# A change to a kernel

A Trainium2 kernel in raw Bass. Each change is traced through the code before it is run; then its result is given, and at the end why.

## The inputs

From the reference program:

~~~python
kernel_name = 'mk_adaln_d1_jaxref_r8_c4fe39'
~~~

The reference program's inputs, by name, type and shape:

~~~text
L0_attn_x: float32 [4, 256, 256]
L0_attn_wq: float32 [256, 2048]
L0_attn_wk: float32 [256, 512]
L0_attn_wv: float32 [256, 512]
L0_attn_wo: float32 [2048, 256]
L0_ffn_gate_w: float32 [64, 256]
L0_ffn_w_gate: float32 [64, 256, 176]
L0_ffn_w_up: float32 [64, 256, 176]
L0_ffn_w_down: float32 [64, 176, 256]
L0_ffn_sw_gate: float32 [256, 352]
L0_ffn_sw_up: float32 [256, 352]
L0_ffn_sw_down: float32 [352, 256]
L0_c: float32 [4, 256]
L0_wmod: float32 [256, 1536]
~~~

## The kernel

This version passes the check below. Parts that the changes do not touch are left out, as marked.

~~~python
from contextlib import ExitStack
import concourse.bass as bass
from concourse import mybir
from concourse.alu_op_type import AluOpType as ALU
ACT = mybir.ActivationFunctionType
F32 = mybir.dt.float32
F32R = mybir.dt.float32r
BF16 = mybir.dt.bfloat16
U32 = mybir.dt.uint32
AX_X = mybir.AxisListType.X
P = 128
BATCH, SEQ, D = 4, 256, 256
HEADS, KV_HEADS, HD = 16, 4, 128
GROUP = HEADS // KV_HEADS
EXPERTS, TOPK, CAP = 64, 6, 32
INTER, SHARED = 176, 352
T = BATCH * SEQ
TT = T // P
DC = D // P
BT = SEQ // P
EPS = 1e-5
PER = P // CAP
GROUPS = EXPERTS // PER
IA, IB = 96, 80
SM = [128, 128, 96]
RING = 6
ROW_BUFS = 3
ROW = D + EXPERTS
PEELED = GROUPS % RING
ROUNDS = GROUPS // RING
BIG = 3.0e38
PASSES = [(0, 0), (0, 1), (1, 0)]
CHUNK = 1024
CH_K, CH_V, CH_Q, CH_O = 0, 2, [1, 3, 4, 5], [6, 7, 8, 9]
CHUNKS = 10
POOL_OUT = [1, 2]
LOW_POOL = 3
PJ_ROPE = [0, 1, 2, 3, 6, 7, 8, 9, 10, 11]
PJ_V = [4, 5]
PJ_MIX = [(12, 13), (14, 15), (16, 17), (18, 19)]
PJ_USES = 20
WORK_SCORE = [0, 1, 2, 3, 4, 5, 9, 10, 11, 15, 16, 17]
WORK_TRANS = [6, 7, 8, 12, 13, 14, 18, 19, 20, 21, 22, 23]
WORK_USES = 24
IN_LOOP = ["h_t", "logits", "gu0", "gu1", "key_t", "gu2", "down"]
AT_END = ["h_t", "logits", "key_t", "tok_t", "down"]
POST_USES = len(IN_LOOP)
def need(eng, sem, value):
    if not isinstance(value, int) or value > 0:
        eng.wait_ge(sem, value)
def alone(eng, passed):
    eng.sem_inc(passed)
class Steps:
    def __init__(self, eng, sem, base):
        self.eng, self.sem, self.base, self.n = eng, sem, base, 0
    def done(self, ins):
        self.n += 1
        ins.then_inc(self.sem, 1)
    def wait(self):
        self.eng.wait_ge(self.sem, self.base + self.n)
def bass_adaln_attention_moe(nc, x, c_t, wmod, wq, wk, wv, wo, gate_t, w_gate, w_up, w_down_a, w_down_b,
                             sw_gate, sw_up, sw_down, rope, masks, small, iota_row, out):
    ctx = ExitStack()
    with ctx:
        def sb(name, shape, dt=F32):
            return ctx.enter_context(nc.sbuf_tensor(name, shape, dt))
        def sem(name):
            return ctx.enter_context(nc.semaphore(name))
        bank = [ctx.enter_context(nc.psum_tensor(f"bank{i}", [P, 512], F32)) for i in range(8)]
        pj, work, wo_bank, post = bank[0:2], bank[2:6], bank[6], bank[7]
        acc, gt_bank, ht_bank, gu_bank, y_bank = bank[0:4], bank[4], bank[5], bank[6], bank[7]
        end_bank = bank[4:7]
        SLOT = 2 * PER * DC * INTER + 2 * PER * D
        with nc.sbuf_tensor("weights", [P, CHUNKS * 2 * CHUNK], F32R) as weights:
            pass
        slots = sb("slots", [P, CHUNKS * 2 * CHUNK])
        wmod_at = CH_O[0] * 2 * CHUNK
        wmod_s = slots[:, wmod_at:wmod_at + 3072].rearrange("p (c n) -> p c n", c=DC)
        def chunk(k):
            return weights[:, k * 2 * CHUNK:(k + 1) * 2 * CHUNK].rearrange("p (r n) -> p r n", r=2)
        def by_feature(k):
            return chunk(k).rearrange("p r (c n) -> p r c n", c=DC)
        def slot(u):
            mem, at = ((slots, 0), (slots, SLOT), (area, LATE + SLOT), (slots, 2 * SLOT), (slots, 3 * SLOT),
                       (area, LATE))[u]
            base = mem[:, at:at + SLOT]
            n = PER * DC * INTER
            gu = base[:, 0:2 * n].rearrange("p (m j c i) -> p m j c i", m=2, j=PER, c=DC)
            wa = base[0:IA, 2 * n:2 * n + PER * D].rearrange("p (j d) -> p j d", j=PER)
            wb = base[0:IB, 2 * n + PER * D:SLOT].rearrange("p (j d) -> p j d", j=PER)
            return gu, wa, wb
        LATE = 4320
# ... lines 93 to 125 left out
        ident = sb("ident", [P, P])
# ... lines 127 to 130 left out
        small_s = sb("small_s", [P, TT + PER])
        rank = small_s[:, 0:TT]
        quad = small_s[:, TT:TT + PER]
        row_s = sb("row_s", [P, BT, ROW])
        xn_s = row_s[:, :, 0:D]
        h_t = sb("h_t", [P, DC, SEQ])
        modr_s = mod_s[0:BATCH, :]
        modq_s = h_t[0:BATCH]
        tail_s = sb("tail_s", [P, 2 * CHUNK])
        stage = [tail_s[:, i * CHUNK:(i + 1) * CHUNK] for i in range(2)]
        sh_s = tail_s[:, 0:3 * SEQ].rearrange("p (m s) -> p m s", m=3)
        eg_s = tail_s[:, 3 * SEQ:5 * SEQ].rearrange("p (m s) -> p m s", m=2)
        tg_s = tail_s[:, 5 * SEQ:6 * SEQ]
        tmp_s = tail_s[:, 6 * SEQ:8 * SEQ].rearrange("p (t d) -> p t d", t=BT)
        out_tmp = tail_s[:].rearrange("p (b t d) -> p b t d", b=BATCH, t=BT)
        cand = [sb(f"cand{i}", [EXPERTS, CAP + SEQ]) for i in range(2)]
        ct_s = sb("ct_s", [P, DC, BATCH])
# ... lines 148 to 167 left out
        tok_f = sb("tok_f", [P, GROUPS])
        tok_i = sb("tok_i", [P, GROUPS], U32)
        w_slot = sb("w_slot", [P, 2])
        zero_s = sb("zero_s", [P, 512], BF16)
        mod_d = nc.dram_tensor("mod_d", (BATCH, 4 * D), F32, kind="Internal").ap()
        rows_d = nc.dram_tensor("rows_d", (T, ROW), F32, kind="Internal").ap()
        in_c, in_x0, in_x, in_mod_t, in_mod, in_small = (sem("in_c"), sem("in_x0"), sem("in_x"), sem("in_mod_t"),
                                                         sem("in_mod"), sem("in_small"))
        in_rope, in_mask, in_tail = sem("in_rope"), sem("in_mask"), sem("in_tail")
        in_stage = [sem("in_stage0"), sem("in_stage1")]
        w_hi_ready, w_lo_pool, w_lo_dve, h_hi_ready = (sem("w_hi_ready"), sem("w_lo_pool"), sem("w_lo_dve"),
                                                       sem("h_hi_ready"))
        mix_hi0, mix_hi1 = sem("mix_hi0"), sem("mix_hi1")
        in_iota, in_gb, in_modrow = sem("in_iota"), sem("in_gb"), sem("in_modrow")
        in_gu = [sem(f"in_gu{u}") for u in range(RING)]
        in_wd = [sem(f"in_wd{u}") for u in range(RING)]
        mod_stored, row_stored, out_stored = sem("mod_stored"), sem("row_stored"), sem("out_stored")
        ce_ready, silu_c, mod_mm, modt_mm, mod_rows, modt_ready = (
            sem("ce_ready"), sem("silu_c"), sem("mod_mm"), sem("modt_mm"), sem("mod_rows"), sem("modt_ready"))
# ... lines 187 to 215 left out
        POST_STEPS, EXP_STEPS = 20, 2
        def pj_release(b, n):
            if n in PJ_ROPE:
                return swap_done, 10 * b + PJ_ROPE.index(n) + 1
            if n in PJ_V:
                return v_out, 2 * b + PJ_V.index(n) + 1
            g = [n in m for m in PJ_MIX].index(True)
            return (mix_out0, 4 * b + g + 1) if PJ_MIX[g][0] == n else (mix_out1, 4 * b + g + 1)
        def work_release(b, n):
            if n < 0:
                return work_release(b - 1, n + WORK_USES)
            if n in WORK_SCORE:
                return exp_done, 12 * b + WORK_SCORE.index(n) + 1
            g, i = divmod(WORK_TRANS.index(n), 3)
            return (trans_out0, 4 * b + g + 1) if i == 0 else (trans_out12, 8 * b + 2 * g + i)
        def heads_of(r):
            return k_s[:, 2 * r:2 * r + 2] if r < 2 else q_s[:, (r // 2 - 1) % 2, 2 * (r % 2):2 * (r % 2) + 2]
        def split(k):
            return (w_lo_pool, k + 1) if k < LOW_POOL else (w_lo_dve, k + 1 - LOW_POOL)
        def roped(b, r):
            return (rope_first, 4 * b + r + 1) if r < 4 else (rope_rest, 6 * b + r - 3)
        def gathered(g):
            return 16 * (g // ROW_BUFS + 1)
        block = ctx.enter_context(nc.Block())
        @block.sync
        def _(sp):
            wmod_d = wmod.rearrange("(c p) n -> p c n", p=P)
            x_d = x.rearrange("b (t p) d -> p (b t) d", p=P)
            sp.dma_start(x_s[:, 0:BT, :], x_d[:, 0:BT, :]).then_inc(in_x0, 16)
            sp.dma_start(ct_s[:], c_t.rearrange("(c p) b -> p c b", p=P)).then_inc(in_c, 16)
            sp.dma_start(small_s[:], small).then_inc(in_small, 16)
            sp.dma_start(ident[:], masks[:, 2, :]).then_inc(in_small, 16)
            sp.dma_start(wmod_s[:, :, 0:2 * D], wmod_d[:, :, 0:2 * D]).then_inc(in_mod_t, 16)
            def load_chunk(k):
                if k >= 2:
                    sp.wait_ge(*split(k - 2))
                if k in CH_O:
                    g, n = CH_O.index(k), GROUP * HD
                    src, parts = wo[g * n:(g + 1) * n, :].rearrange("(h p) n -> p h n", p=P), GROUP
                elif k in CH_Q:
                    g, n = CH_Q.index(k), GROUP * HD
                    src, parts = wq.rearrange("(c p) n -> p c n", p=P)[:, :, g * n:(g + 1) * n], DC
                else:
                    src, parts = (wk if k == CH_K else wv).rearrange("(c p) n -> p c n", p=P), DC
                sp.dma_start(stage[k % 2].rearrange("p (c n) -> p c n", c=parts), src).then_inc(in_stage[k % 2], 16)
            load_chunk(0)
            sp.dma_start(rope_s, rope).then_inc(in_rope, 16)
            load_chunk(1)
            sp.dma_start(mask_in, masks).then_inc(in_mask, 16)
            load_chunk(2)
            sp.dma_start(wmod_s[:, :, 2 * D:], wmod_d[:, :, 2 * D:]).then_inc(in_mod, 16)
            sp.dma_start(x_s[:, BT:, :], x_d[:, BT:, :]).then_inc(in_x, 16)
            for k in range(3, CH_O[0]):
                load_chunk(k)
            sp.dma_start(gate_s[:], gate_t.rearrange("(c p) n -> p c n", p=P)).then_inc(in_tail, 16)
            sp.dma_start(swg_s[:], sw_gate.rearrange("(c p) n -> p c n", p=P)).then_inc(in_tail, 16)
            sp.dma_start(swu_s[:], sw_up.rearrange("(c p) n -> p c n", p=P)).then_inc(in_tail, 16)
            sp.dma_start(swd_s[:, 0:2, :], sw_down[0:256, :].rearrange("(m p) n -> p m n", p=P)).then_inc(in_tail, 16)
            sp.dma_start(swd_s[0:SM[2], 2, :], sw_down[256:SHARED, :]).then_inc(in_tail, 16)
            def load_gate_up(u, g):
                gu, wa, wb = slot(u)
                for m, w in enumerate((w_gate, w_up)):
                    sp.dma_start(gu[:, m].rearrange("p j c i -> p (j c i)"),
                                 w[bass.ds(g, 1)].rearrange("g p n -> (g p) n")).then_inc(in_gu[u], 16)
            def load_down(u, g):
                gu, wa, wb = slot(u)
                sp.dma_start(wa.rearrange("p j d -> p (j d)"),
                             w_down_a[bass.ds(g, 1)].rearrange("g p n -> (g p) n")).then_inc(in_wd[u], 16)
                sp.dma_start(wb.rearrange("p j d -> p (j d)"),
                             w_down_b[bass.ds(g, 1)].rearrange("g p n -> (g p) n")).then_inc(in_wd[u], 16)
            def load_slot(u, g):
                load_gate_up(u, g)
                load_down(u, g)
            sp.wait_ge(mod_mm, 2)
            load_chunk(CH_O[0])
            sp.wait_ge(mod_rows, 4)
            sp.dma_start(mod_d, modr_s).then_inc(mod_stored, 16)
            for k in CH_O[1:]:
                load_chunk(k)
            sp.wait_ge(mod_stored, 16)
            sp.dma_start(mod_s[:], mod_d[0, :].partition_broadcast(P)).then_inc(in_modrow, 16)
            def row_step(b):
                sp.wait_ge(score_ready, b)
                row = bass.ds((b - 1) * SEQ, SEQ)
                sp.dma_start(rows_d[row, :].rearrange("(t p) n -> p t n", p=P), row_s[:]).then_inc(row_stored, 16)
                sp.wait_ge(row_stored, 16 * b)
                if isinstance(b, int):
                    sp.wait_ge(pj_full, PJ_USES * b + PJ_ROPE[-1] + 1)
                    load_slot(0, 0)
                    load_slot(1, 1)
                    sp.wait_ge(*roped(b, 9))
                    load_slot(2, 2)
                    sp.wait_ge(wo_full, KV_HEADS * b + 2)
                    load_slot(3, 3)
                sp.wait_ge(post_done, b)
                sp.dma_start(mod_s[:], mod_d[bass.ds(b, 1), :].rearrange("b n -> (b n)").partition_broadcast(P))\
                  .then_inc(in_modrow, 16)
# ... lines 313 to 333 left out
        def _(pool):
            nc.gpsimd.memset(half[:], -0.5).then_inc(sentinels, 1)
            nc.gpsimd.memset(lg[:, :, EXPERTS:], -BIG).then_inc(sentinels, 1)
            nc.gpsimd.memset(pick[:, :, TOPK:], -BIG).then_inc(sentinels, 1)
            nc.gpsimd.memset(zero_s[:], 0.0).then_inc(sentinels, 1)
            pool.wait_ge(sentinels, 1)
            def first_norm(b):
                pool.wait_ge(var1, b + 1)
                nc.gpsimd.tensor_tensor(rstd[:], var[:], half[:], ALU.pow).then_inc(rstd1, 1)
            def split_low(k):
                pool.wait_ge(w_hi_ready, k + 1)
                nc.gpsimd.tensor_tensor(chunk(k)[:, 1], stage[k % 2], chunk(k)[:, 0].bitcast(F32),
                                        ALU.subtract).then_inc(w_lo_pool, 1)
            first_norm(0)
            for k in range(LOW_POOL):
                split_low(k)
            pool.wait_ge(in_rope, 16)
            def sines(b, r):
                pool.wait_ge(swap_done, 10 * b + r + 1)
                sin = rope_s[:, 3 if r < 2 else 1, :]
                nc.gpsimd.tensor_tensor(swap_s[:, r % 2], swap_s[:, r % 2],
                                        sin.unsqueeze(1).to_broadcast([P, 2, SEQ]), ALU.mult).then_inc(sin_done, 1)
                if r >= 4:
                    pool.wait_ge(sin_done, 10 * b + r + 1)
                    nc.gpsimd.tensor_tensor(heads_of(r), heads_of(r), swap_s[:, r % 2], ALU.add)\
                      .then_inc(rope_rest, 1)
            def normalise(b, g):
                pool.wait_ge(rinv_done, 4 * b + g + 1)
                for t in range(BT):
                    probs = prob_far[:, g % 2, :, t * P:(t + 1) * P]
                    nc.gpsimd.tensor_tensor(probs, probs,
                                            rinv[:, g % 2, GROUP:].unsqueeze(2).to_broadcast([P, GROUP, P]),
                                            ALU.mult).then_inc(norm_far, 1)
            def row_step(b, tail):
                if tail:
                    pool.wait_ge(pj_full, PJ_USES * (b - 1) + PJ_ROPE[-1] + 1)
                    row = h_all[:, :, bass.ds(b * SEQ, SEQ)]
                    nc.gpsimd.tensor_copy(h_cur[:, 0], row).then_inc(h_hi_ready, 1)
                    pool.wait_ge(h_hi_ready, b)
                    alone(pool, pool_passed)
                    nc.gpsimd.tensor_tensor(h_cur[:, 1], row, h_cur[:, 0].bitcast(F32), ALU.subtract)\
                      .then_inc(h_ready, 1)
                sines(b, 0)
                sines(b, 1)
                sines(b, 2)
                if tail:
                    pool.wait_ge(var2, b)
                    nc.gpsimd.tensor_tensor(rstd[:], var[:], half[:], ALU.pow).then_inc(rstd2, 1)
                else:
                    first_norm(1)
                sines(b, 3)
                sines(b, 4)
                sines(b, 5)
                if not tail:
                    first_norm(2)
                sines(b, 6)
                normalise(b, 0)
                sines(b, 7)
                if not tail:
                    first_norm(3)
                sines(b, 8)
                normalise(b, 1)
                sines(b, 9)
                normalise(b, 2)
                normalise(b, 3)
# ... lines 399 to 401 left out
            pool.wait_ge(var2, BATCH)
            nc.gpsimd.tensor_tensor(rstd[:], var[:], half[:], ALU.pow).then_inc(rstd2, 1)
            pool.wait_ge(tok_ready, 1)
            pool.wait_ge(row_stored, 16 * BATCH)
# ... lines 406 to 412 left out
            for b in POOL_OUT:
                pool.wait_ge(out_scaled, b + 1)
                tiles = x_s[:, BT * b:BT * b + BT, :]
                nc.gpsimd.tensor_tensor(tiles, tiles, out_tmp[:, b], ALU.add).then_inc(out_ready[b], 1)
        @block.scalar
        def _(act):
            act.wait_ge(in_c, 16)
            nc.scalar.activation(ce_s[:], ct_s[:], ACT.Exp, scale=-1.0).then_inc(ce_ready, 1)
            def swap(b, r):
                act.wait_ge(cos_done, 10 * b + r + 1)
                need(act, *(roped(b, r - 2) if r >= 2 else roped(b - 1, r + 8)))
                src = pj[PJ_ROPE[r] % 2][:].rearrange("p (h s) -> p h s", h=2)
                nc.scalar.activation(swap_s[0:64, r % 2], src[64:128], ACT.Copy)
                nc.scalar.activation(swap_s[64:128, r % 2], src[0:64], ACT.Copy).then_inc(swap_done, 1)
            def split_high(k):
                act.wait_ge(in_stage[k % 2], 16 * (k // 2 + 1))
                nc.scalar.activation(chunk(k)[:, 0], stage[k % 2], ACT.Copy).then_inc(w_hi_ready, 1)
            def values(b, t):
                act.wait_ge(pj_full, PJ_USES * b + PJ_V[t] + 1)
                nc.scalar.activation(v_s[:, t, :], pj[PJ_V[t] % 2][:], ACT.Copy).then_inc(v_out, 1)
            def exps(b, s):
                g, i = divmod(s, 3)
                act.wait_ge(max_done, 12 * b + s + 1)
                scores = work[WORK_SCORE[s] % 4]
                heads = range(GROUP) if i == 0 else (2 * i - 2, 2 * i - 1)
# ... lines 438 to 445 left out
            def take_far(b, g):
                for i in (1, 2):
                    act.wait_ge(tr_full, 12 * b + 3 * g + i + 1)
                    nc.scalar.activation(prob_t[:, i, :], work[WORK_TRANS[3 * g + i] % 4][:], ACT.Copy).then_inc(trans_out12, 1)
            def take_mix(b, g):
                n = PJ_MIX[g][1]
                act.wait_ge(pj_full, PJ_USES * b + n + 1)
                nc.scalar.activation(mix_s[:, g % 2, 1, 0], pj[n % 2][:], ACT.Copy).then_inc(mix_hi1, 1)
            def router_exp(pb):
                act.wait_ge(nv_ready, pb + 1)
                for t in range(BT):
                    last = nc.scalar.activation(row_s[:, t, D:ROW], lg[:, t, 0:EXPERTS], ACT.Exp,
                                                bias=nv[:, t:t + 1], accum_out=sm[:, t:t + 1])
                last.then_inc(se_ready, 1)
            def shared_tanh(pb, m):
                act.wait_ge(post_full, POST_USES * pb + IN_LOOP.index(f"gu{m}") + 1)
                nc.scalar.activation(eg_s[0:SM[m], m % 2], post[0:SM[m], 0:SEQ], ACT.Tanh, scale=0.5)\
                  .then_inc(eg_ready, 1)
            def row_step(b, tail):
                swap(b, 0)
                swap(b, 1)
                if not tail:
                    split_high(3)
                swap(b, 2)
                swap(b, 3)
                values(b, 0)
                values(b, 1)
                if not tail:
                    split_high(4)
                swap(b, 4)
                exps(b, 0)
                swap(b, 5)
                exps(b, 1)
                if tail:
                    router_exp(b - 1)
                else:
                    split_high(5)
                exps(b, 2)
                swap(b, 6)
                if tail:
                    shared_tanh(b - 1, 0)
                exps(b, 3)
                if not tail:
                    split_high(6)
                swap(b, 7)
                exps(b, 4)
                if tail:
                    shared_tanh(b - 1, 1)
                else:
                    split_high(7)
                exps(b, 5)
                swap(b, 8)
                take_far(b, 0)
                swap(b, 9)
                if not tail:
                    split_high(8)
                exps(b, 6)
                take_mix(b, 0)
                exps(b, 7)
                exps(b, 8)
                if tail:
                    shared_tanh(b - 1, 2)
                else:
                    split_high(9)
                take_far(b, 1)
                exps(b, 9)
                take_mix(b, 1)
                exps(b, 10)
                exps(b, 11)
                take_far(b, 2)
                take_mix(b, 2)
                take_far(b, 3)
                take_mix(b, 3)
            for k in range(3):
                split_high(k)
            row_step(0, False)
            with act.Fori(1, BATCH) as b:
                row_step(b, True)
            router_exp(BATCH - 1)
            act.wait_ge(score_ready, BATCH)
            nc.scalar.dma_start(rows_d[(BATCH - 1) * SEQ:T, :].rearrange("(t p) n -> p t n", p=P),
                                row_s[:]).then_inc(row_stored, 16)
            for m in range(3):
                act.wait_ge(end_full, m + 1)
                need(act, end_free, m - 1)
                nc.scalar.activation(eg_s[0:SM[m], m % 2], end_bank[m][0:SM[m], 0:SEQ], ACT.Tanh, scale=0.5)\
                  .then_inc(eg_ready, 1)
            def group_step(g, u, rows=True, ends=True):
                if rows:
                    act.wait_ge(gt_full, g + 1)
                    nc.scalar.activation(hb_t[:, u % 2], gt_bank[:, 0:DC * P].rearrange("p (c s) -> p c s", c=DC),
                                         ACT.Copy).then_inc(hb_ready, 1)
                if ends:
                    act.wait_ge(ht_full, g)
                    nc.scalar.activation(hid_ta, ht_bank[0:IA, 0:P], ACT.Copy)
                    nc.scalar.activation(hid_tb, ht_bank[0:IB, P:2 * P], ACT.Copy).then_inc(hid_t_ready, 1)
                if rows:
                    act.wait_ge(gu_full, g + 1)
                    nc.scalar.activation(eg_x, gu_bank[:, 0:INTER], ACT.Tanh, scale=0.5).then_inc(eg_x_ready, 1)
                if ends:
                    act.wait_ge(y_full, g)
                    act.wait_ge(w_ready, g)
                    v = (u + 1) % 2
                    need(act, back_done, g - 2)
# ... lines 550 to 558 left out
        def _(dve):
            V = nc.vector
# ... lines 561 to 565 left out
            pre.wait()
            V.tensor_tensor(ct_s[:], ct_s[:], ce_s[:], ALU.mult).then_inc(silu_c, 1)
            def norm_stats(step, tile0, var_sem):
                for t in range(BT):
                    last = V.bn_stats(stat[:, t, :], x_s[:, bass.ds(tile0 + t, 1), :].rearrange("p t d -> p (t d)"))
                step.done(last)
                step.wait()
                alone(dve, dve_passed)
                for t in range(BT):
                    last = V.bn_aggr(mv[:, t, :], stat[:, t, :])
                step.done(last)
                step.wait()
                V.tensor_scalar(var[:], mv[:, :, 1], EPS, None, ALU.add).then_inc(var_sem, 1)
            def norm_apply(dst, tile0, t):
                return V.tensor_scalar(dst, x_s[:, bass.ds(tile0 + t, 1), :].rearrange("p t d -> p (t d)"),
                                       mv[:, t, 0:1], rstd[:, t:t + 1], ALU.subtract, ALU.mult)
            def first_stats(b):
                dve.wait_ge(in_x0 if b == 0 else in_x, 16)
                norm_stats(pre, b * BT, var1)
            def first_apply(b):
                dve.wait_ge(rstd1, b + 1)
                for t in range(BT):
                    last = norm_apply(xn_s[:, t, :], b * BT, t)
                last.then_inc(xn_ready, 1)
            def first_take(b):
# ... lines 591 to 598 left out
                if b == 0:
                    dve.wait_ge(xt_free, 1)
                    pre.done(V.tensor_copy(h_cur[:, 0], row))
                    pre.wait()
                    V.tensor_tensor(h_cur[:, 1], row, h_cur[:, 0].bitcast(F32), ALU.subtract).then_inc(h_ready, 1)
            def take_modulation(m):
                dve.wait_ge(mod_mm, m + 1)
                if m == 0:
                    V.tensor_copy(modr_s[:, D:2 * D], post[0:BATCH, D:2 * D]).then_inc(mod_rows, 1)
                else:
                    V.tensor_scalar(modr_s[:, 2 * D:3 * D], post[0:BATCH, 0:D], 1.0, None, ALU.add)\
# ... lines 610 to 621 left out
            first_apply(0)
            dve.wait_ge(modt_mm, 1)
            mt = wo_bank[:, 0:16].rearrange("p (m c b) -> p m c b", m=2, c=DC)
            V.tensor_copy(modt_s[:, 0], mt[:, 0]).then_inc(modt_ready, 1)
# ... lines 626 to 630 left out
            V.tensor_copy(mask_far[:, :, 1], mask_in[:, 0].unsqueeze(1).to_broadcast([P, 2, P])).then_inc(consts, 1)
            V.tensor_copy(ident_b[:], mask_in[:, 2]).then_inc(consts, 1)
            dve.wait_ge(consts, 4)
            dve.wait_ge(in_rope, 16)
            def split_low(k):
                dve.wait_ge(w_hi_ready, k + 1)
                V.tensor_tensor(chunk(k)[:, 1], stage[k % 2], chunk(k)[:, 0].bitcast(F32), ALU.subtract)\
                 .then_inc(w_lo_dve, 1)
            def cosines(b, r):
                dve.wait_ge(pj_full, PJ_USES * b + PJ_ROPE[r] + 1)
                cos = rope_s[:, 2 if r < 2 else 0, :].unsqueeze(1).to_broadcast([P, 2, SEQ])
                V.tensor_tensor(heads_of(r), pj[PJ_ROPE[r] % 2][:].rearrange("p (h s) -> p h s", h=2), cos,
                                ALU.mult).then_inc(cos_done, 1)
            def rotate(b, r):
                dve.wait_ge(sin_done, 10 * b + r + 1)
                dve.wait_ge(cos_done, 10 * b + r + 1)
                V.tensor_tensor(heads_of(r), heads_of(r), swap_s[:, r % 2], ALU.add).then_inc(rope_first, 1)
            def maxima(b, s):
                g, i = divmod(s, 3)
                dve.wait_ge(sc_full, 12 * b + s + 1)
                heads = GROUP if i == 0 else 2
                lo = 0 if i == 0 else GROUP + 2 * (i - 1)
                V.tensor_reduce(nmax[:, g % 2, lo:lo + heads],
                                work[WORK_SCORE[s] % 4][:].rearrange("p (h k) -> p h k", h=heads),
                                AX_X, ALU.max, negate=True).then_inc(max_done, 1)
            def inverses(b, g):
                dve.wait_ge(exp_done, 12 * b + 3 * g + 3)
                V.reciprocal(rinv[:, g % 2], psum_p[:, g % 2]).then_inc(rinv_done, 1)
                dve.wait_ge(rinv_done, 4 * b + g + 1)
                V.tensor_tensor(prob_near[:, g % 2], prob_near[:, g % 2],
                                rinv[:, g % 2, 0:GROUP].unsqueeze(2).to_broadcast([P, GROUP, P]),
                                ALU.mult).then_inc(norm_near, 1)
            def take_near(b, g):
                dve.wait_ge(tr_full, 12 * b + 3 * g + 1)
                V.tensor_copy(prob_t[:, 0, :], work[WORK_TRANS[3 * g] % 4][:]).then_inc(trans_out0, 1)
            def take_mix(b, g):
                n = PJ_MIX[g][0]
                dve.wait_ge(pj_full, PJ_USES * b + n + 1)
                V.tensor_copy(mix_s[:, g % 2, 0, 0], pj[n % 2][:]).then_inc(mix_hi0, 1)
                for t, hi_sem, lo_sem in ((0, mix_hi0, mix_out0), (1, mix_hi1, mix_out1)):
                    dve.wait_ge(hi_sem, 4 * b + g + 1)
                    V.tensor_tensor(mix_s[:, g % 2, t, 1], pj[PJ_MIX[g][t] % 2][:],
                                    mix_s[:, g % 2, t, 0].bitcast(F32), ALU.subtract).then_inc(lo_sem, 1)
            class Tail:
                def __init__(self, pb, order):
                    self.pb, self.order, self.step = pb, order, Steps(dve, post_step, pb * POST_STEPS)
                    self.tiles = x_s[:, bass.ds(pb * BT, BT), :]
                def residual(self):
                    dve.wait_ge(wo_full, KV_HEADS * (self.pb + 1))
                    dve.wait_ge(in_modrow, 16 * (self.pb + 1))
                    V.tensor_tensor(tmp_s[:], wo_bank[:].rearrange("p (t d) -> p t d", t=BT),
                                    mod_s[:, 0:D].unsqueeze(1).to_broadcast([P, BT, D]), ALU.mult)\
                     .then_inc(wo_free, 1)
                def residual_add(self):
                    dve.wait_ge(wo_free, self.pb + 1)
                    self.step.done(V.tensor_tensor(self.tiles, self.tiles, tmp_s[:], ALU.add))
                    self.step.wait()
                def stats(self):
                    norm_stats(self.step, self.pb * BT, var2)
# ... lines 690 to 702 left out
                def full(self, use):
                    dve.wait_ge(post_full, POST_USES * self.pb + self.order.index(use) + 1)
                def take_h(self):
                    self.full("h_t")
                    V.tensor_copy(h_t[:], post[:].rearrange("p (c s) -> p c s", c=DC)).then_inc(post_free, 1)
                def top6(self):
                    self.full("logits")
# ... lines 710 to 729 left out
                def scores(self):
                    dve.wait_ge(se_ready, self.pb + 1)
                    self.step.done(V.reciprocal(sm[:], sm[:]))
                    self.step.wait()
                    for t in range(BT):
                        last = V.tensor_scalar(row_s[:, t, D:ROW], row_s[:, t, D:ROW], sm[:, t:t + 1], None, ALU.mult)
                    last.then_inc(score_ready, 1)
                def shared_hidden(self, m, src=post, free=None):
                    dve.wait_ge(eg_ready, 3 * self.pb + m + 1)
                    n, eg = SM[m], eg_s[:, m % 2]
                    if free is not None and m:
                        dve.wait_ge(free, m)
                    self.step.done(V.scalar_tensor_tensor(tg_s[0:n], eg[0:n], 1.0, src[0:n, 0:SEQ],
                                                          ALU.add, ALU.mult))
                    self.step.wait()
                    V.scalar_tensor_tensor(sh_s[0:n, m], src[0:n, SEQ:2 * SEQ], 0.5, tg_s[0:n], ALU.mult, ALU.mult)\
                     .then_inc(post_free if free is None else free, 1)
                def take_key(self):
                    self.full("key_t")
                    V.tensor_copy(cand[0][:, CAP:], post[0:EXPERTS, 0:SEQ]).then_inc(post_free, 1)
                def first_round(self, r):
                    if r == 0:
# ... lines 752 to 762 left out
                def shared_out(self):
                    self.full("down")
                    V.tensor_tensor(tmp_s[:], post[:].rearrange("p (t d) -> p t d", t=BT),
                                    mod_s[:, 3 * D:4 * D].unsqueeze(1).to_broadcast([P, BT, D]), ALU.mult)\
                     .then_inc(post_free, 1)
                    dve.wait_ge(post_free, POST_USES * self.pb + len(self.order))
                    V.tensor_tensor(self.tiles, self.tiles, tmp_s[:], ALU.add).then_inc(post_done, 1)
            def row_step(b, tail):
                cosines(b, 0)
                cosines(b, 1)
                if not tail:
                    split_low(3)
                rotate(b, 0)
                if tail:
                    tail.residual()
                cosines(b, 2)
                tail.residual_add() if tail else first_stats(1)
                cosines(b, 3)
# ... lines 781 to 888 left out
            def group_step(g, u, rows=True, ends=True, count=None):
# ... lines 890 to 903 left out
                if ends:
# ... lines 905 to 909 left out
                    V.scalar_tensor_tensor(y_lo[v][:], y_bank[:, 0:D], w_slot[:, v:v + 1], y_hi[v][:].bitcast(F32),
                                           ALU.mult, ALU.subtract).then_inc(lo_ready, 1)
            for u in range(PEELED):
                group_step(u, u, ends=u > 0, count=gathered(u))
# ... lines 914 to 933 left out
        @block.tensor
        def _(pe):
            mm = nc.tensor.matmul
            def modulation(m):
                pe.wait_ge(in_mod, 16)
                for c in range(DC):
                    last = mm(post[0:BATCH, :], ct_s[:, c, :], wmod_s[:, c, 512 * (m + 1):512 * (m + 2)],
                              start=(c == 0), stop=(c == DC - 1))
                last.then_inc(mod_mm, 1)
            def first_rows(b):
                pe.wait_ge(xn_ready, b + 1)
                for c in range(DC):
                    for t in range(BT):
                        last = nc.tensor.transpose(post[:, c * SEQ + t * P:c * SEQ + t * P + P],
                                                   xn_s[:, t, c * P:c * P + P], ident[:])
                last.then_inc(xt_full, 1)
            pe.wait_ge(in_small, 32)
            first_rows(0)
            pe.wait_ge(in_mod_t, 16)
            pe.wait_ge(silu_c, 1)
            for m in range(2):
                for c2 in range(DC):
                    at = (m * DC + c2) * BATCH
                    for c in range(DC):
                        last = mm(wo_bank[:, at:at + BATCH], wmod_s[:, c, m * D + c2 * P:m * D + c2 * P + P],
                                  ct_s[:, c, :], start=(c == 0), stop=(c == DC - 1))
            last.then_inc(modt_mm, 1)
            def pj_take(b, n):
                need(pe, *(pj_release(b, n - 2) if n >= 2 else pj_release(b - 1, n + PJ_USES - 2)))
                return pj[n % 2]
            def project(b, r):
                dst = pj_take(b, PJ_ROPE[r])
                k = CH_K if r < 2 else CH_Q[(r - 2) // 2]
                if isinstance(b, int):
                    pe.wait_ge(*split(k))
                for i in range(2):
                    h = 2 * (r % 2) + i
                    for c in range(DC):
                        for u, v in PASSES:
                            last = mm(dst[:, i * SEQ:(i + 1) * SEQ], by_feature(k)[:, u, c, h * HD:(h + 1) * HD],
                                      h_cur[:, v, c, :], start=(c == u == v == 0), stop=(c == DC - 1 and u == 1))
                last.then_inc(pj_full, 1)
            def project_v(b, t):
                dst = pj_take(b, PJ_V[t])
                if isinstance(b, int):
                    pe.wait_ge(*split(CH_V))
                for c in range(DC):
                    for u, v in PASSES:
                        last = mm(dst[:], h_cur[:, u, c, t * P:(t + 1) * P], by_feature(CH_V)[:, v, c, :],
                                  start=(c == u == v == 0), stop=(c == DC - 1 and u == 1))
                last.then_inc(pj_full, 1)
# ... lines 985 to 1013 left out
            def mix(b, g):
                v = [v_s[:, t, g * HD:(g + 1) * HD] for t in range(BT)]
                pe.wait_ge(v_out, 2 * b + 2)
                dst = pj_take(b, PJ_MIX[g][0])
                pe.wait_ge(trans_out0, 4 * b + g + 1)
                mm(dst[:], v[0], prob_t[:, 0, :], start=True, stop=True).then_inc(pj_full, 1)
                dst = pj_take(b, PJ_MIX[g][1])
                pe.wait_ge(trans_out12, 8 * b + 2 * g + 2)
                mm(dst[:], v[0], prob_t[:, 1, :], start=True, stop=False)
                mm(dst[:], v[1], prob_t[:, 2, :], start=False, stop=True).then_inc(pj_full, 1)
            def project_out(b, g):
                if g == 0:
                    need(pe, wo_free, b)
                if isinstance(b, int):
                    pe.wait_ge(*split(CH_O[g]))
                w = chunk(CH_O[g]).rearrange("p r (h n) -> p r h n", h=GROUP)
                for t, out_sem in enumerate((mix_out0, mix_out1)):
                    pe.wait_ge(out_sem, 4 * b + g + 1)
                    for h in range(GROUP):
                        for u, v in PASSES:
                            last = mm(wo_bank[:, t * D:(t + 1) * D], mix_s[:, g % 2, t, u, h * P:(h + 1) * P],
                                      w[:, v, h, :], start=(g == t == h == u == v == 0),
                                      stop=(g == KV_HEADS - 1 and h == GROUP - 1 and u == 1), skip_group_check=True)
                last.then_inc(wo_full, 1)
            class Tail:
                def __init__(self, pb, order):
                    self.pb, self.order = pb, order
                def take(self, use):
                    need(pe, post_free, POST_USES * self.pb + self.order.index(use))
                def rows_t(self):
                    pe.wait_ge(h2_ready, self.pb + 1)
                    for c in range(DC):
                        for t in range(BT):
                            last = nc.tensor.transpose(post[:, c * SEQ + t * P:c * SEQ + t * P + P],
                                                       row_s[:, t, c * P:c * P + P], ident[:])
                    last.then_inc(post_full, 1)
                def logits(self):
                    self.take("logits")
                    for t in range(BT):
                        for c in range(DC):
                            last = mm(post[:, t * EXPERTS:(t + 1) * EXPERTS], h_t[:, c, t * P:(t + 1) * P],
                                      gate_s[:, c, :], start=(c == 0), stop=(c == DC - 1))
                    last.then_inc(post_full, 1)
                def gate_up(self, m, dst=post, release=None):
                    if release:
                        pe.wait_ge(*release)
                    else:
                        self.take(f"gu{m}")
                    n = SM[m]
                    for i, w in enumerate((swg_s, swu_s)):
                        for c in range(DC):
                            last = mm(dst[0:n, i * SEQ:(i + 1) * SEQ], w[:, c, m * P:m * P + n], h_t[:, c, :],
                                      start=(c == 0), stop=(c == DC - 1))
                    last.then_inc(end_full if release else post_full, 1)
                def keys_t(self):
                    self.take("key_t")
                    pe.wait_ge(key_ready, self.pb + 1)
                    alone(pe, pe_passed)
                    for t in range(BT):
                        last = nc.tensor.transpose(post[0:EXPERTS, t * P:(t + 1) * P], key[:, t, :], ident[:])
                    last.then_inc(post_full, 1)
                def down(self):
                    self.take("down")
                    for t in range(BT):
                        for m, n in enumerate(SM):
                            last = mm(post[:, t * D:(t + 1) * D], sh_s[0:n, m, t * P:(t + 1) * P], swd_s[0:n, m, :],
                                      start=(m == 0), stop=(m == 2))
                    last.then_inc(post_full, 1)
# ... lines 1082 to 1142 left out
                if tail:
                    tail.down()
                transpose_probs(b, 3)
                project_out(b, 2)
                mix(b, 3)
            row_step(0, None)
            pe.wait_ge(in_tail, 80)
            with pe.Fori(1, BATCH) as b:
                row_step(b, Tail(b - 1, IN_LOOP))
            project_out(BATCH - 1, 3)
            tail = Tail(BATCH - 1, AT_END)
            last_uses = [pj_release(BATCH - 1, PJ_USES - 2), pj_release(BATCH - 1, PJ_USES - 1),
                         work_release(BATCH - 1, WORK_USES - 4), work_release(BATCH - 1, WORK_USES - 3)]
# ... lines 1156 to 1164 left out
            pe.wait_ge(tok_e_ready, 1)
            nc.tensor.transpose(post[0:CAP, 0:EXPERTS], tok_e[:], ident[0:EXPERTS, 0:EXPERTS]).then_inc(post_full, 1)
            tail.gate_up(2, end_bank[2], (wo_free, BATCH))
            pe.wait_ge(end_free, 3)
            def group_step(g, u, rows=True, ends=True, back=True, count=None, fills=None, ended=None, final=False):
# ... lines 1170 to 1190 left out
                if ends:
                    pe.wait_ge(hid_ready, g)
                    need(pe, hid_t_ready, g - 1)
                    nc.tensor.transpose(ht_bank[0:IA, 0:P], hid_x[:, 0:IA], ident[:])
                    nc.tensor.transpose(ht_bank[0:IB, P:2 * P], hid_x[:, IA:INTER], ident[:]).then_inc(ht_full, 1)
                if rows:
                    pe.wait_ge(hb_ready, g + 1)
# ... lines 1198 to 1215 left out
            def fill(g):
                return 32 * (g // RING + 1)
# ... lines 1218 to 1230 left out
def kernel(L0_attn_x, L0_attn_wq, L0_attn_wk, L0_attn_wv, L0_attn_wo, L0_ffn_gate_w, L0_ffn_w_gate, L0_ffn_w_up,
# ... lines 1232 to 1236 left out
    def halves(w, heads):
        return np.ascontiguousarray(np.asarray(w).reshape(D, heads, HD // 2, 2).transpose(0, 1, 3, 2).reshape(D, -1))
    def by_group(w):
        w = np.asarray(w).reshape(GROUPS, PER, DC, P, INTER)
        return np.ascontiguousarray(w.transpose(0, 3, 1, 2, 4)).reshape(GROUPS, P, PER * DC * INTER)
# ... lines 1242 to 1249 left out
    masks = np.stack([np.where(ki <= qi, 0.0, -1e30), np.where(ki >= qi, 0.0, -1e30), np.eye(P)], axis=1).astype(f32)
    rank = T - (np.arange(TT)[None, :] * P + np.arange(P)[:, None])
    quad = np.arange(P)[:, None] // CAP == np.arange(PER)[None, :]
    small = np.concatenate([rank, quad], axis=1).astype(f32)
# ... lines 1254 to 1265 left out
    for name, a in arrays.items():
        a = np.ascontiguousarray(a)
        given[f"in_{name}"] = a
        ins.append(nc.dram_tensor(f"in_{name}", a.shape, mybir.dt.from_np(a.dtype), kind="ExternalInput").ap())
    res = nc.dram_tensor("out_0", (BATCH, SEQ, D), F32, kind="ExternalOutput").ap()
# ... lines 1271 to 1274 left out
~~~

## The check

Each version is built for the chip and then run in the instruction-level simulator with its race detector on. The run must end, and the outputs must be finite and agree with the reference within bounds. A version can fail by a data race, a semaphore race, a deadlock, NaN or inf, wrong values, a read of memory that it has not written, or a refusal by the build. The simulator fills memory that was never written with NaN and refuses most reads of bytes that still belong to an earlier tile. The race detector takes semaphore waits and drains, with what follows from them, as order. Queue order serves between TensorE's matmuls and transposes, except in the row-tile case below; on another engine it does not order a compute instruction's write after an earlier compute instruction's read, whatever the distance. It also counts as data races, when nothing orders them, two engines on one PSUM bank and 32-partition quadrant, reads included; two matmuls from different row tiles of one tiling mode into one bank and quadrant; and two Pool instructions in which different Q7 cores both read or both write the same 16 partitions, the cores being counted from each operand's start partition. A wait on an engine's compute instruction covers its earlier compute instructions. Most reads of SBUF or PSUM bytes last written under another tensor's name are refused, padding included.

## Change 1, to the kernel above

~~~diff
--- before.py
+++ after.py
@@ -34,7 +34,7 @@
 CH_K, CH_V, CH_Q, CH_O = 0, 2, [1, 3, 4, 5], [6, 7, 8, 9]
 CHUNKS = 10
 POOL_OUT = [1, 2]
-LOW_POOL = 3
+LOW_POOL = 4
 PJ_ROPE = [0, 1, 2, 3, 6, 7, 8, 9, 10, 11]
 PJ_V = [4, 5]
 PJ_MIX = [(12, 13), (14, 15), (16, 17), (18, 19)]
@@ -74,10 +74,10 @@
         with nc.sbuf_tensor("weights", [P, CHUNKS * 2 * CHUNK], F32R) as weights:
             pass
         slots = sb("slots", [P, CHUNKS * 2 * CHUNK])
-        wmod_at = CH_O[0] * 2 * CHUNK
-        wmod_s = slots[:, wmod_at:wmod_at + 3072].rearrange("p (c n) -> p c n", c=DC)
         def chunk(k):
             return weights[:, k * 2 * CHUNK:(k + 1) * 2 * CHUNK].rearrange("p (r n) -> p r n", r=2)
+        def loaded(k):
+            return slots[:, (2 * k + 1) * CHUNK:(2 * k + 2) * CHUNK]
         def by_feature(k):
             return chunk(k).rearrange("p r (c n) -> p r c n", c=DC)
         def slot(u):
@@ -136,8 +136,9 @@
         h_t = sb("h_t", [P, DC, SEQ])
         modr_s = mod_s[0:BATCH, :]
         modq_s = h_t[0:BATCH]
-        tail_s = sb("tail_s", [P, 2 * CHUNK])
-        stage = [tail_s[:, i * CHUNK:(i + 1) * CHUNK] for i in range(2)]
+        tail_s = sb("tail_s", [P, 8 * SEQ])
+        wmod_t = slots[:, 2 * CHUNK * CH_O[3]:2 * CHUNK * CH_O[3] + 4 * D].rearrange("p (c n) -> p c n", c=DC)
+        wmod_r = tail_s[:].rearrange("p (c n) -> p c n", c=DC)
         sh_s = tail_s[:, 0:3 * SEQ].rearrange("p (m s) -> p m s", m=3)
         eg_s = tail_s[:, 3 * SEQ:5 * SEQ].rearrange("p (m s) -> p m s", m=2)
         tg_s = tail_s[:, 5 * SEQ:6 * SEQ]
@@ -171,10 +172,10 @@
         zero_s = sb("zero_s", [P, 512], BF16)
         mod_d = nc.dram_tensor("mod_d", (BATCH, 4 * D), F32, kind="Internal").ap()
         rows_d = nc.dram_tensor("rows_d", (T, ROW), F32, kind="Internal").ap()
-        in_c, in_x0, in_x, in_mod_t, in_mod, in_small = (sem("in_c"), sem("in_x0"), sem("in_x"), sem("in_mod_t"),
-                                                         sem("in_mod"), sem("in_small"))
+        in_c, in_x0, in_x, in_mod_t, in_mod, in_ident = (sem("in_c"), sem("in_x0"), sem("in_x"), sem("in_mod_t"),
+                                                         sem("in_mod"), sem("in_ident"))
         in_rope, in_mask, in_tail = sem("in_rope"), sem("in_mask"), sem("in_tail")
-        in_stage = [sem("in_stage0"), sem("in_stage1")]
+        in_chunk = [sem(f"in_chunk{k}") for k in range(CHUNKS)]
         w_hi_ready, w_lo_pool, w_lo_dve, h_hi_ready = (sem("w_hi_ready"), sem("w_lo_pool"), sem("w_lo_dve"),
                                                        sem("h_hi_ready"))
         mix_hi0, mix_hi1 = sem("mix_hi0"), sem("mix_hi1")
@@ -241,14 +242,11 @@
         def _(sp):
             wmod_d = wmod.rearrange("(c p) n -> p c n", p=P)
             x_d = x.rearrange("b (t p) d -> p (b t) d", p=P)
+            sp.dma_start(ct_s[:], c_t.rearrange("(c p) b -> p c b", p=P)).then_inc(in_c, 16)
+            sp.dma_start(wmod_t, wmod_d[:, :, 0:2 * D]).then_inc(in_mod_t, 16)
             sp.dma_start(x_s[:, 0:BT, :], x_d[:, 0:BT, :]).then_inc(in_x0, 16)
-            sp.dma_start(ct_s[:], c_t.rearrange("(c p) b -> p c b", p=P)).then_inc(in_c, 16)
-            sp.dma_start(small_s[:], small).then_inc(in_small, 16)
-            sp.dma_start(ident[:], masks[:, 2, :]).then_inc(in_small, 16)
-            sp.dma_start(wmod_s[:, :, 0:2 * D], wmod_d[:, :, 0:2 * D]).then_inc(in_mod_t, 16)
+            sp.dma_start(ident[:], masks[:, 2, :]).then_inc(in_ident, 16)
             def load_chunk(k):
-                if k >= 2:
-                    sp.wait_ge(*split(k - 2))
                 if k in CH_O:
                     g, n = CH_O.index(k), GROUP * HD
                     src, parts = wo[g * n:(g + 1) * n, :].rearrange("(h p) n -> p h n", p=P), GROUP
@@ -257,16 +255,18 @@
                     src, parts = wq.rearrange("(c p) n -> p c n", p=P)[:, :, g * n:(g + 1) * n], DC
                 else:
                     src, parts = (wk if k == CH_K else wv).rearrange("(c p) n -> p c n", p=P), DC
-                sp.dma_start(stage[k % 2].rearrange("p (c n) -> p c n", c=parts), src).then_inc(in_stage[k % 2], 16)
-            load_chunk(0)
+                sp.dma_start(loaded(k).rearrange("p (c n) -> p c n", c=parts), src).then_inc(in_chunk[k], 16)
+            load_chunk(CH_K)
+            load_chunk(CH_Q[0])
             sp.dma_start(rope_s, rope).then_inc(in_rope, 16)
-            load_chunk(1)
+            load_chunk(CH_V)
+            load_chunk(CH_Q[1])
             sp.dma_start(mask_in, masks).then_inc(in_mask, 16)
-            load_chunk(2)
-            sp.dma_start(wmod_s[:, :, 2 * D:], wmod_d[:, :, 2 * D:]).then_inc(in_mod, 16)
+            sp.dma_start(wmod_r, wmod_d[:, :, 2 * D:]).then_inc(in_mod, 16)
             sp.dma_start(x_s[:, BT:, :], x_d[:, BT:, :]).then_inc(in_x, 16)
-            for k in range(3, CH_O[0]):
+            for k in (*CH_Q[2:], *CH_O):
                 load_chunk(k)
+            sp.dma_start(small_s[:], small).then_inc(in_tail, 16)
             sp.dma_start(gate_s[:], gate_t.rearrange("(c p) n -> p c n", p=P)).then_inc(in_tail, 16)
             sp.dma_start(swg_s[:], sw_gate.rearrange("(c p) n -> p c n", p=P)).then_inc(in_tail, 16)
             sp.dma_start(swu_s[:], sw_up.rearrange("(c p) n -> p c n", p=P)).then_inc(in_tail, 16)
@@ -286,12 +286,8 @@
             def load_slot(u, g):
                 load_gate_up(u, g)
                 load_down(u, g)
-            sp.wait_ge(mod_mm, 2)
-            load_chunk(CH_O[0])
             sp.wait_ge(mod_rows, 4)
             sp.dma_start(mod_d, modr_s).then_inc(mod_stored, 16)
-            for k in CH_O[1:]:
-                load_chunk(k)
             sp.wait_ge(mod_stored, 16)
             sp.dma_start(mod_s[:], mod_d[0, :].partition_broadcast(P)).then_inc(in_modrow, 16)
             def row_step(b):
@@ -342,7 +338,7 @@
                 nc.gpsimd.tensor_tensor(rstd[:], var[:], half[:], ALU.pow).then_inc(rstd1, 1)
             def split_low(k):
                 pool.wait_ge(w_hi_ready, k + 1)
-                nc.gpsimd.tensor_tensor(chunk(k)[:, 1], stage[k % 2], chunk(k)[:, 0].bitcast(F32),
+                nc.gpsimd.tensor_tensor(chunk(k)[:, 1], loaded(k), chunk(k)[:, 0].bitcast(F32),
                                         ALU.subtract).then_inc(w_lo_pool, 1)
             first_norm(0)
             for k in range(LOW_POOL):
@@ -425,8 +421,10 @@
                 nc.scalar.activation(swap_s[0:64, r % 2], src[64:128], ACT.Copy)
                 nc.scalar.activation(swap_s[64:128, r % 2], src[0:64], ACT.Copy).then_inc(swap_done, 1)
             def split_high(k):
-                act.wait_ge(in_stage[k % 2], 16 * (k // 2 + 1))
-                nc.scalar.activation(chunk(k)[:, 0], stage[k % 2], ACT.Copy).then_inc(w_hi_ready, 1)
+                act.wait_ge(in_chunk[k], 16)
+                if k == CH_O[3]:
+                    act.wait_ge(modt_mm, 1)
+                nc.scalar.activation(chunk(k)[:, 0], loaded(k), ACT.Copy).then_inc(w_hi_ready, 1)
             def values(b, t):
                 act.wait_ge(pj_full, PJ_USES * b + PJ_V[t] + 1)
                 nc.scalar.activation(v_s[:, t, :], pj[PJ_V[t] % 2][:], ACT.Copy).then_inc(v_out, 1)
@@ -464,8 +462,6 @@
             def row_step(b, tail):
                 swap(b, 0)
                 swap(b, 1)
-                if not tail:
-                    split_high(3)
                 swap(b, 2)
                 swap(b, 3)
                 values(b, 0)
@@ -516,7 +512,7 @@
                 take_mix(b, 2)
                 take_far(b, 3)
                 take_mix(b, 3)
-            for k in range(3):
+            for k in range(LOW_POOL):
                 split_high(k)
             row_step(0, False)
             with act.Fori(1, BATCH) as b:
@@ -634,7 +630,7 @@
             dve.wait_ge(in_rope, 16)
             def split_low(k):
                 dve.wait_ge(w_hi_ready, k + 1)
-                V.tensor_tensor(chunk(k)[:, 1], stage[k % 2], chunk(k)[:, 0].bitcast(F32), ALU.subtract)\
+                V.tensor_tensor(chunk(k)[:, 1], loaded(k), chunk(k)[:, 0].bitcast(F32), ALU.subtract)\
                  .then_inc(w_lo_dve, 1)
             def cosines(b, r):
                 dve.wait_ge(pj_full, PJ_USES * b + PJ_ROPE[r] + 1)
@@ -770,8 +766,6 @@
             def row_step(b, tail):
                 cosines(b, 0)
                 cosines(b, 1)
-                if not tail:
-                    split_low(3)
                 rotate(b, 0)
                 if tail:
                     tail.residual()
@@ -937,7 +931,7 @@
             def modulation(m):
                 pe.wait_ge(in_mod, 16)
                 for c in range(DC):
-                    last = mm(post[0:BATCH, :], ct_s[:, c, :], wmod_s[:, c, 512 * (m + 1):512 * (m + 2)],
+                    last = mm(post[0:BATCH, :], ct_s[:, c, :], wmod_r[:, c, 2 * D * m:2 * D * (m + 1)],
                               start=(c == 0), stop=(c == DC - 1))
                 last.then_inc(mod_mm, 1)
             def first_rows(b):
@@ -947,17 +941,17 @@
                         last = nc.tensor.transpose(post[:, c * SEQ + t * P:c * SEQ + t * P + P],
                                                    xn_s[:, t, c * P:c * P + P], ident[:])
                 last.then_inc(xt_full, 1)
-            pe.wait_ge(in_small, 32)
-            first_rows(0)
             pe.wait_ge(in_mod_t, 16)
             pe.wait_ge(silu_c, 1)
             for m in range(2):
                 for c2 in range(DC):
                     at = (m * DC + c2) * BATCH
                     for c in range(DC):
-                        last = mm(wo_bank[:, at:at + BATCH], wmod_s[:, c, m * D + c2 * P:m * D + c2 * P + P],
+                        last = mm(wo_bank[:, at:at + BATCH], wmod_t[:, c, m * D + c2 * P:m * D + c2 * P + P],
                                   ct_s[:, c, :], start=(c == 0), stop=(c == DC - 1))
             last.then_inc(modt_mm, 1)
+            pe.wait_ge(in_ident, 16)
+            first_rows(0)
             def pj_take(b, n):
                 need(pe, *(pj_release(b, n - 2) if n >= 2 else pj_release(b - 1, n + PJ_USES - 2)))
                 return pj[n % 2]
@@ -1146,7 +1140,7 @@
                 project_out(b, 2)
                 mix(b, 3)
             row_step(0, None)
-            pe.wait_ge(in_tail, 80)
+            pe.wait_ge(in_tail, 96)
             with pe.Fori(1, BATCH) as b:
                 row_step(b, Tail(b - 1, IN_LOOP))
             project_out(BATCH - 1, 3)
~~~

### Trace

1. The diff, in order.
 - `LOW_POOL` goes 3 to 4, so `split(k)` and the Pool's share of low halves change.
 - `wmod_s` is dropped. `loaded(k)` is added: `slots` columns (2k+1)*1024 to (2k+2)*1024.
 - `stage` is dropped. `tail_s` stays 2048 columns (8*256). `wmod_t` sits in `slots` at 18432 to 19456, and `wmod_r` is all of `tail_s`.
 - `in_small` becomes `in_ident`. Two `in_stage` semaphores become ten `in_chunk`.
 - SP: loads are reordered, the `split(k - 2)` wait and the `mod_mm` wait are removed, and `small_s` moves to `in_tail`.
 - Pool, ACT, DVE: splits read `loaded(k)`. ACT waits `modt_mm` for chunk 9. Chunk 3 moves out of `row_step`.
 - PE: `modulation` reads `wmod_r`, the modt matmuls read `wmod_t` and come before `first_rows(0)`, and `in_tail` is waited to 96.

2. `LOW_POOL = 4`. Pool runs `for k in range(LOW_POOL): split_low(k)`, so k = 0..3 and `w_lo_pool` ends at 4. `split(3)` is (`w_lo_pool`, 4), `split(4)` is (`w_lo_dve`, 1), and `split(9)` is (`w_lo_dve`, 6). DVE drops `split_low(3)`, so its first increment should be chunk 4's. Its later split calls lie in omitted `row_step` lines that the diff does not alter. On ACT, `split_high` runs 0..3 up front, then 4, 5, 6, 7, 8, 9 in `row_step`, so `w_hi_ready` reaches k+1 exactly with chunk k. The counts agree.

3. Does `loaded(k)` hit the right bytes? For k=0 it is columns 1024..2048, for k=5 11264..12288, for k=9 19456..20480. `chunk(k)[:, 0]` is 2k*1024..(2k+1)*1024 and `chunk(k)[:, 1]` is exactly `loaded(k)`, given that `weights` is opened and closed just before `slots` and has the same size. The DMA writes under `slots`. ACT reads `loaded(k)` under `slots` and writes the other half under `weights`. The low split reads `loaded(k)` under `slots` and `chunk(k)[:, 0]` under `weights`, then writes `chunk(k)[:, 1]` under `weights`. Each read uses the name of the last writer. PE later reads both halves through `by_feature` or `chunk`, under `weights`.

4. Is the in-place subtract safe? Input and output cover identical addresses in the same order, one element for one element, in fp32. The Trainium skill warns about partial overlap when a single-source instruction uses a two-port mode. This is `tensor_tensor` with two tensor inputs, and the skill says it has no such mode. On Pool each core handles its own 16 partitions. ACT must have finished reading `loaded(k)`: `pool.wait_ge(w_hi_ready, k + 1)` and the DVE counterpart follow ACT's completion increment. That settles the overwrite.

5. The removed `split(k - 2)` wait protected the two recycled stage buffers. Ten separate destinations now exist, each written once, with load order 0, 1, 2, 3, 4, 5, 6, 7, 8, 9. `act.wait_ge(in_chunk[k], 16)` needs the full sixteen of one DMA on its own semaphore, so one DMA's partial counts cannot satisfy another's wait. The source views are unchanged: two parts of 512 columns, or four of 256, fill 1024.

6. What else did that wait order? Old `load_chunk(2)` held back the second `x_s` DMA, and `load_chunk(5)` held back `gate_s`, `swg_s`, `swu_s` and `swd_s`. Could those share bytes with something read early, such as `mask_in` or `rope_s`? Their definitions are in the omitted lines 93 to 130 and 148 to 167. The printed lines show no sharing, so no fault can be based on it; a small residue of doubt stays.

7. `wmod_t`: 2*1024*9 = 18432, length 4*D = 1024, so two parts of 512 match `wmod_d[:, :, 0:2 * D]`. This is chunk 9's high half. It touches neither `loaded(8)` (17408..18432) nor `loaded(9)` (from 19456). Can ACT overwrite it too early? `split_high(9)` has `act.wait_ge(modt_mm, 1)`, and that increment sits on the last of the modt matmuls. TensorE matmuls complete in program order by the Trainium skill, and the check counts a wait as covering earlier instructions. PE itself waits `in_mod_t` to 16 before reading. Closed by the new ACT wait.

8. `wmod_r`: old columns 512*(m+1)..512*(m+2) of 1536 become 512*m..512*(m+1) of the last 1024, so m=0 is 0..512 and m=1 is 512..1024. The 1024-by-2 view fills 2048. PE waits `in_mod` to 16. Who next writes `tail_s`? `tmp_s` is written by DVE in the tail of row 1, after `take_modulation(m)` waited `mod_mm` to m+1. `eg_s` is written by ACT after a `post_full` increment from PE tail work in row 1. `tg_s` and `sh_s` follow on DVE. The old stage occupied these bytes through row 0, so the row-0 phase had no other use visible. All these writers follow the modulation reads.

9. PE order: the modt matmuls wait `silu_c`; DVE issues that from `ct_s` and `ce_s` before any norm work, and ACT produces `ce_s` after `in_c`. Then `first_rows(0)` waits `xn_ready`, from `first_apply(0)`, whose `rstd1` comes from Pool's `first_norm(0)`. DVE's `dve.wait_ge(modt_mm, 1)` comes after `first_apply(0)`. Is there a cycle? modt needs nothing from `first_rows`, so none arises; the new order relaxes DVE's wait. The banks differ: `wo_bank` is bank 6, `post` is bank 7. `ident` is waited through `in_ident` 16 before the first transpose.

10. `small_s` now arrives late. SP queues six transfers on `in_tail`: `small_s`, `gate_s`, `swg_s`, `swu_s`, and two for `swd_s`, so 96, the full total. PE waits for it before the row 1 loop, and later engines follow through `post_full`. The printed `rank` and `quad` definitions have no printed device consumer; any consumers are in omitted lines (`first_round`, `score` and the ending among the candidates). A later consumer that follows a row-1 `post_full` is ordered.

11. Deadlock on early chunk 3: ACT waits only for `in_chunk[3]`, a DMA with no SP wait before it. Pool then waits `w_hi_ready` 4 before `sines`, and nothing in those four splits needs PE. SP's removed `mod_mm` wait only guarded old `wmod_s` bytes. `mod_rows` 4 still guards the store from `modr_s`, and `mod_stored` still precedes the overwrite of `mod_s`.

12. Slot reloads in the last row: slots 0 and 1 cover 0..9728 (chunks 0 to 4) and wait for the last row's final projection; slot 3 covers 9728..14592 (into chunk 7) and waits `wo_full` 4*b+2. Those waits follow, through PE's `split` waits, the low splits, the high splits and the `in_chunk` DMAs. The new DMA writes are therefore ordered before the reloads.

13. Space is flat: `tail_s` is the same size and `slots` is unchanged. Eight more semaphores are needed against the 256 on the core, of which some are reserved, with a visible count below. Operand types match the old splits.

14. Weighing: no printed line yields a fault. The riskiest new access is ACT's overwrite of `wmod_t` by chunk 9's high half, closed by `act.wait_ge(modt_mm, 1)`; the in-place low split is closed by `w_hi_ready`. The residue is aliasing or early consumers in omitted lines. The forecast is that the version passes.

Verdict before the run: it passes the check (chance of passing: 86 in 100).

### Result

The version passed the check.

## Why change 1 passed

A near version failed with a semaphore race:

~~~text
SemaphoreRace: SP (I-70) increments semaphore 105:in_small from 16 to 32 and is not ordered after PE (I-1953)'s wait for it >= 16, which can be met by SP (I-55) (incremented it to 16) and also by this update: on hardware the wait may pass after either.
~~~

From that version to this one:

~~~diff
--- before.py
+++ after.py
@@ -173,6 +173,6 @@
         mod_d = nc.dram_tensor("mod_d", (BATCH, 4 * D), F32, kind="Internal").ap()
         rows_d = nc.dram_tensor("rows_d", (T, ROW), F32, kind="Internal").ap()
-        in_c, in_x0, in_x, in_mod_t, in_mod, in_small = (sem("in_c"), sem("in_x0"), sem("in_x"), sem("in_mod_t"),
-                                                         sem("in_mod"), sem("in_small"))
+        in_c, in_x0, in_x, in_mod_t, in_mod, in_ident = (sem("in_c"), sem("in_x0"), sem("in_x"), sem("in_mod_t"),
+                                                         sem("in_mod"), sem("in_ident"))
         in_rope, in_mask, in_tail = sem("in_rope"), sem("in_mask"), sem("in_tail")
         in_chunk = [sem(f"in_chunk{k}") for k in range(CHUNKS)]
@@ -246,5 +246,5 @@
             sp.dma_start(wmod_t, wmod_d[:, :, 0:2 * D]).then_inc(in_mod_t, 16)
             sp.dma_start(x_s[:, 0:BT, :], x_d[:, 0:BT, :]).then_inc(in_x0, 16)
-            sp.dma_start(ident[:], masks[:, 2, :]).then_inc(in_small, 16)
+            sp.dma_start(ident[:], masks[:, 2, :]).then_inc(in_ident, 16)
             def load_chunk(k):
                 if k in CH_O:
@@ -267,5 +267,5 @@
             for k in (*CH_Q[2:], *CH_O):
                 load_chunk(k)
-            sp.dma_start(small_s[:], small).then_inc(in_small, 16)
+            sp.dma_start(small_s[:], small).then_inc(in_tail, 16)
             sp.dma_start(gate_s[:], gate_t.rearrange("(c p) n -> p c n", p=P)).then_inc(in_tail, 16)
             sp.dma_start(swg_s[:], sw_gate.rearrange("(c p) n -> p c n", p=P)).then_inc(in_tail, 16)
@@ -951,5 +951,5 @@
                                   ct_s[:, c, :], start=(c == 0), stop=(c == DC - 1))
             last.then_inc(modt_mm, 1)
-            pe.wait_ge(in_small, 16)
+            pe.wait_ge(in_ident, 16)
             first_rows(0)
             def pj_take(b, n):
@@ -1141,5 +1141,5 @@
                 mix(b, 3)
             row_step(0, None)
-            pe.wait_ge(in_tail, 80)
+            pe.wait_ge(in_tail, 96)
             with pe.Fori(1, BATCH) as b:
                 row_step(b, Tail(b - 1, IN_LOOP))
~~~

The easiest place to break is PE's first use of `ident`. `first_rows(0)` transposes with `ident[:]` behind `pe.wait_ge(in_ident, 16)`, and the only printed increment of `in_ident` is the `ident` load. Only that DMA can meet the wait.

In the near version the `ident` load and the later `small_s` load both incremented `in_small`, while PE waited for 16 of an eventual 32. The message reports SP (I-70) raising it from 16 to 32 unordered with PE (I-1953)'s wait, which SP (I-55) was meant to meet. The message names no buffers, but these are the two printed increments of `in_small`, in this order, and SP issues fourteen other loads between them (ten chunks, `rope`, `masks`, `wmod_r` and the second part of `x_s`), which fits I-55 for `ident` and I-70 for `small_s`.

The deciding rule is in the message: a wait that either of two unordered increments can meet. The Trainium skill's DMA page gives the mechanism: engines add their ones separately, so two DMAs in flight on one semaphore can fill 16 before the first has landed. On a chip the transposes could then read an incomplete `ident` (not run).

The original waited for 32, the sum of both loads. Here `small_s` joins `in_tail`, six loads in all, and `pe.wait_ge(in_tail, 96)` again equals the full total.

The chunk-9 overwrite of `wmod_t` is held by `act.wait_ge(modt_mm, 1)`, and each chunk load has its own `in_chunk[k]`.

The trace in hindsight. Step 10 came nearest to deciding it: six transfers of 16 make 96, "the full total". Step 5 gave the needed rule for `in_chunk`, one DMA per semaphore, but step 9 closed `ident` with "waited through `in_ident` 16" without saying that no other load increments it. That is the point where the near version failed. Recounted: `split(9)` is 6, a slot is 4864 columns, slot 3 spans 9728..14592, and eight semaphores are added; all agree.

Step 6 (aliasing of early loads), step 8 (`take_modulation` calls) and step 10 (consumers of `rank` and `quad`) rested partly on left-out lines. The pass settles those doubts for the check.

To carry over. When DMA loads are reordered or moved between semaphores, list every increment of each semaphore and check that each wait either takes the full total or cannot be met by a later load. Here a wait for 16 on a semaphore shared by two unordered loads raced, while a single-load semaphore and a wait for all 96 did not.
